# A change to a kernel

A Trainium2 kernel in raw Bass. Each change is traced through the code before it is run; then its result is given, and at the end why.

## The inputs

From the reference program:

~~~python
kernel_name = 'mk_audio_tower_d2_tok_audfeat512_r4_c8bde2'
~~~

The reference program's inputs, by name, type and shape:

~~~text
x: float32 [16, 750, 64]
L0_tok_W: float32 [128, 320]
L0_tok_b: float32 [128]
L0_tok_gamma: float32 [128]
L0_tok_beta: float32 [128]
L0_attn_Wg: float32 [384, 128]
L0_attn_bg: float32 [384]
L0_attn_Wlr: float32 [1, 128]
L0_attn_blr: float32 [1]
L0_attn_Wo: float32 [128, 128]
L0_attn_bo: float32 [128]
L0_ffn_gate_weight: float32 [128, 16]
L0_ffn_w1: float32 [16, 128, 128]
L0_ffn_b1: float32 [16, 128]
L0_ffn_w2: float32 [16, 128, 128]
L0_ffn_b2: float32 [16, 128]
L1_attn_video_embeds: float32 [64, 12, 128]
L1_attn_ln1_g: float32 [128]
L1_attn_ln1_b: float32 [128]
L1_attn_Wq: float32 [128, 128]
L1_attn_bq: float32 [128]
L1_attn_Wk: float32 [128, 128]
L1_attn_bk: float32 [128]
L1_attn_Wv: float32 [128, 128]
L1_attn_bv: float32 [128]
L1_attn_Wo: float32 [128, 128]
L1_attn_bo: float32 [128]
L1_attn_Wl: float32 [128, 128]
L1_attn_bl: float32 [128]
L1_attn_ln2_g: float32 [128]
L1_attn_ln2_b: float32 [128]
L1_attn_ln3_g: float32 [128]
L1_attn_ln3_b: float32 [128]
L1_ffn_gate_w: float32 [128, 8]
L1_ffn_gate_b: float32 [8]
L1_ffn_w1: float32 [8, 128, 256]
L1_ffn_b1: float32 [8, 256]
L1_ffn_w2: float32 [8, 256, 128]
L1_ffn_b2: float32 [8, 128]
~~~

## The kernel

This version passes the check below. Parts that the changes do not touch are left out, as marked.

~~~python
from contextlib import ExitStack
import numpy as np
import concourse.bass as bass
from concourse import mybir
ALU = mybir.AluOpType
ACT = mybir.ActivationFunctionType
F32 = mybir.dt.float32
BF16 = mybir.dt.bfloat16
AX_X = mybir.AxisListType.X
P = 128
B = 16
T_IN = 750
CTX = 5
T = T_IN - CTX + 1
C = 128
NC = 6
LAST = T - (NC - 1) * P
TP = NC * P
NCH = B * NC
PAIRS = B // 2
HALF_T = T // 2
GC = 3
GW = GC * P
LEVELS = (2, 4, 8, 16, 32, 64)
NL = len(LEVELS)
E0 = 16
CAP = T // E0 * 2
E1 = 8
NV = 64
# ... lines 30 to 36 stand in the diff
    pass
def phase_scope(nc):
    stack = ExitStack()
    def sb(name, shape, dt=F32):
        return stack.enter_context(nc.sbuf_tensor(name, shape, dt))
    def sem(name):
        return stack.enter_context(nc.semaphore(name))
    return stack, sb, sem
def conv_phase(nc, k):
    stack, sb, sem = phase_scope(nc)
    with stack:
# ... lines 48 to 59 left out
        with nc.Block() as block:
            @block.sync
            def _(sp):
                for ap, dram in k.first_loads:
                    sp.dma_start(ap, dram).then_inc(w_in, 16)
                for q in range(4):
                    s = slice(q * qb, (q + 1) * qb)
                    sp.dma_start(xw[0:64, s, :], k.xT[:, s, :]).then_inc(x_in[q], 16)
                    sp.dma_start(xw[64:128, s, 0:T_IN - 1], k.xT[:, s, 1:T_IN]).then_inc(x_in[q], 16)
                for ap, dram in k.rest_loads:
                    sp.dma_start(ap, dram).then_inc(rest_in, 16)
# ... lines 71 to 88 left out
            def _(act):
                act.wait_ge(w_in, 16 * len(k.first_loads))
                act.sem_inc(conv_relu, 4)
                with act.Fori(0, PAIRS) as i:
                    for par in range(2):
                        b = i * 2 + par
                        for half in range(2):
                            act.wait_ge(conv_ps, i * 4 + (par * 2 + half + 1))
                            nc.scalar.activation(yT[:, b, half * HALF_T:(half + 1) * HALF_T],
                                                 k.ps[:, par * 2 + half, 0:HALF_T], ACT.Relu,
                                                 bias=k.conv_b[:, 0:1]).then_inc(conv_relu, 1)
# ... lines 100 to 122 left out
        with nc.Block() as block:
            @block.sync
            def _(sp):
                sp.wait_ge(rest_in, 16 * len(k.rest_loads))
            @block.gpsimd
            def _(pool):
                nc.gpsimd.memset(k.h[96:128, :, NC - 1, :], 0.0).then_inc(pads, 1)
            @block.vector
            def _(dve):
                with dve.Fori(0, PAIRS) as i:
                    for par in range(2):
                        b = i * 2 + par
                        dve.wait_ge(tr_ps, i * 2 + (par + 1))
                        nc.vector.tensor_scalar(yn[:, par, 0:T], yT[:, b, :], bsc[:, 2:3], bsc[:, 3:4],
                                                ALU.mult, ALU.add).then_inc(yn_ready, 1)
            @block.tensor
            def _(pe):
                pe.sem_inc(tr_ps, 2)
# ... lines 141 to 150 left out
            def _(act):
                act.sem_inc(h_stored, 2)
                act.wait_ge(pads, 1)
                with act.Fori(0, PAIRS) as i:
                    for par in range(2):
                        b = i * 2 + par
                        act.wait_ge(tr_ps, i * 2 + (par + 3))
                        o = par * 1024
                        nc.scalar.activation(k.h[:, b, 0:NC - 1, :],
# ... lines 160 to 179 stand in the diff
                    ins.then_inc(chain, 1)
                    dve.wait_ge(chain, n[0])
                me, ve, mo, vo = (st[:, :, q] for q in (1, 2, 4, 5))
                link(nc.vector.tensor_tensor(tmp[:, 0, :], me, mo, ALU.add))
                link(nc.vector.tensor_tensor(tmp[:, 1, :], me, mo, ALU.subtract))
                link(nc.vector.tensor_tensor(tmp[:, 2, :], ve, vo, ALU.add))
                link(nc.vector.tensor_scalar(k.mean[:, :], tmp[:, 0, :], 0.5, None, ALU.mult))
# ... lines 187 to 193 left out
                if twice:
# ... lines 195 to 198 left out
                    link(nc.vector.tensor_tensor(k.rstd[:, :], k.rstd[:, :], tmp[:, 0, :], ALU.mult))
                assert var_at == 7
            @block.scalar
            def _(act):
                act.wait_ge(chain, 7)
                nc.scalar.activation(tmp[:, 2, :], tmp[:, 1, :], ACT.Sqrt, bias=k.eps[:, 0:1]).then_inc(rooted, 1)
# ... lines 205 to 243 stand in the diff
        nt = NormTranspose(nc, k, "d_", sb, sem)
        kvl = sb("kvl", [P, 12, 2 * C + 1])
        junk = sb("junk", [P, 12, C])
# ... lines 247 to 257 left out
        S = sb("S", [P, 2, P])
# ... lines 259 to 265 left out
        w_ps, w_ready, x_ps, d_ready, t_ps, dt_ready = (sem(x) for x in ("w_ps", "w_ready", "x_ps", "d_ready", "t_ps", "dt_ready"))
        r_ps, r_ready, u_ps, u_ready, sk_ps, s_ready = (
            sem(x) for x in ("r_ps", "r_ready", "u_ps", "u_ready", "sk_ps", "s_ready"))
        kvs_ready, pt_ps, pt_ready, m_ps, m_ready, bb_ready, y_ps, hb_ready, h_ready = (
# ... lines 270 to 479 left out
def expert_choice_phase(nc, k):
    stack, sb, sem = phase_scope(nc)
    with stack:
        nt = NormTranspose(nc, k, "r_", sb, sem)
# ... lines 484 to 492 left out
        gb = sb("gb", [P, 2, TP])
        lg_ps, chain, expd = (sem(x) for x in ("lg_ps", "sm_chain", "sm_exp"))
        tk = [sem("topk0"), sem("topk1")]
        af_ps, af_ready, g_ready, gt_ps, gt_ready = (
            sem(x) for x in ("af_ps", "af_ready", "g_ready", "gt_ps", "gt_ready"))
        PER = 5
        with nc.Block() as block:
            @block.vector
            def _(dve):
# ... lines 502 to 524 left out
                for r in range(rounds):
                    src = AF if r == 0 else work
# ... lines 527 to 544 left out
            def _(act):
# ... lines 546 to 552 left out
                for hf in range(2):
# ... lines 554 to 557 left out
                    nc.scalar.activation(Gt[0:LAST, NC - 1, hf * P:(hf + 1) * P],
                                         k.psf[0:LAST, o + 5 * P:o + 6 * P], ACT.Copy).then_inc(gt_ready, 1)
                act.wait_ge(gt_ready, 2)
            @block.tensor
            def _(pe):
                with pe.Fori(0, PAIRS) as i:
                    nt.tensor(pe, i)
                    pe.wait_ge(nt.moved, i * 4 + 4)
# ... lines 566 to 570 left out
                pe.wait_ge(chain, PAIRS * PER)
                for hf in range(2):
                    for c in range(NC):
                        n = rows(c)
                        last = nc.tensor.transpose(k.psf[:, hf * 1024 + c * P:hf * 1024 + c * P + n],
                                                   aff[0:n, c, hf * P:(hf + 1) * P], k.ident[0:n, 0:n])
                    last.then_inc(af_ps, 1)
                for hf in range(2):
                    pe.wait_ge(g_ready, hf + 1)
                    for c in range(NC):
                        n = rows(c)
# ... lines 582 to 589 stand in the diff
            @block.tensor
            def _(pe):
                for q in range(2 * NC):
# ... lines 593 to 602 left out
            def _(dve):
                for q in range(2 * NC):
                    hf, c = q // NC, q % NC
                    n = rows(c)
                    dve.wait_ge(b2_ps, q + 1)
                    o = (q % 4) * 1024
                    hh = k.h[0:n, hf * 8:(hf + 1) * 8, c, :]
# ... lines 610 to 669 stand in the diff
                    o = 2048 + (u % 2) * 1024 + c * P
                    for f in range(fh):
# ... lines 672 to 686 stand in the diff
        st = sb("vst", [P, NC, 6])
        mv = sb("vmv", [P, NC, 2])
# ... lines 689 to 693 left out
        stats, rooted, chain, normed = sem("v_stats"), sem("v_root"), sem("v_chain"), sem("v_normed")
        vt_ps, vt_ready, k_ps, v_ps, zero, laid, vd_ready = (
            sem(x) for x in ("vt_ps", "vt_ready", "vk_ps", "vv_ps", "v_zero", "v_laid", "vd_ready"))
        with nc.Block() as block:
            @block.gpsimd
            def _(pool):
                nc.gpsimd.memset(k.Kbd, 0.0).then_inc(zero, 1)
                nc.gpsimd.memset(k.Vbd, 0.0).then_inc(zero, 1)
                pool.wait_ge(vt_ready, 1)
                src = vT[:].rearrange("p (v a) -> p v a", a=NV)
                nc.gpsimd.tensor_copy(vD[:, :, 0, :], src)
                nc.gpsimd.tensor_copy(vD[:, :, 1, :], src).then_inc(vd_ready, 1)
            @block.vector
            def _(dve):
                for c in range(NC):
                    nc.vector.bn_stats(st[:, c, :], k.video[:, c, :]).then_inc(stats, 1)
# ... lines 710 to 736 left out
            def _(act):
                act.wait_ge(stats, 2 * NC)
                nc.scalar.activation(r1[:, :], mv[:, :, 1], ACT.Sqrt, bias=k.eps[:, 0:1]).then_inc(rooted, 1)
                act.wait_ge(vt_ps, 1)
                nc.scalar.activation(vT[:, :], k.psf[:, 0:NC * P], ACT.Identity, scale=k.g1[:, 0:1],
                                     bias=k.b1n[:, 0:1]).then_inc(vt_ready, 1)
# ... lines 743 to 758 left out
def attention_phase(nc, k):
    stack, sb, sem = phase_scope(nc)
    with stack:
        nt = NormTranspose(nc, k, "a_", sb, sem)
        qT = sb("qT", [P, 2, TP])
        nm = sb("nm", [P, 2, P], BF16)
        eb = sb("eb", [P, 3, FR, P])
# ... lines 766 to 768 left out
        den = sb("den", [P, 2, P])
        rd = sb("rd", [P, 2, P])
        aT = sb("aT", [P, 2, P])
        q_ps, q_ready, l_ps, m_ready, shifted, e_ready = (
# ... lines 773 to 823 stand in the diff
                    for j in range(ST):
                        e = eb[:, j % 3]
                        pool.wait_ge(e_ready, i * ST + (j + 1))
                        nc.gpsimd.tensor_tensor(t1[:], e[:, 0:6], e[:, 6:12], ALU.add).then_inc(tree, 1)
                        pool.wait_ge(tree, i * (3 * ST) + (3 * j + 1))
                        nc.gpsimd.tensor_tensor(t2[:], t1[:, 0:3], t1[:, 3:6], ALU.add).then_inc(tree, 1)
                        pool.wait_ge(tree, i * (3 * ST) + (3 * j + 2))
                        nc.gpsimd.tensor_tensor(t3[:], t2[:, 0], t2[:, 1], ALU.add).then_inc(tree, 1)
                        pool.wait_ge(tree, i * (3 * ST) + (3 * j + 3))
# ... lines 833 to 878 stand in the diff
        ol = sb("ol", [P, 4, GC, P])
        oT = sb("oT", [P, 4, GC, P])
        normed, scaled, ready, ot_ps, ot_ready, l_ps, z1, done = (
            sem(x) for x in ("on_normed", "on_scaled", "on_ready", "ot_ps", "ot_ready", "lin_ps", "z1", "z_done"))
        def bc(row):
            return row[:, None, :].to_broadcast([P, GC, P])
        with nc.Block() as block:
            @block.vector
            def _(dve):
                with dve.Fori(0, PAIRS) as i:
                    for g in range(4):
                        for j in range(GC):
                            at = i * (2 * NC) + g * GC + j
# ... lines 892 to 894 left out
                        last.then_inc(normed, 1)
                    for g in range(4):
                        b, c0 = i * 2 + g // 2, (g % 2) * GC
                        dve.wait_ge(l_ps, i * 4 + (g + 1))
# ... lines 899 to 904 left out
            def _(pool):
                with pool.Fori(0, PAIRS) as i:
                    for g in range(4):
                        pool.wait_ge(normed, i * 4 + (g + 1))
                        nc.gpsimd.tensor_tensor(ol[:, g], ol[:, g], bc(k.g2), ALU.mult).then_inc(scaled, 1)
                        pool.wait_ge(scaled, i * 4 + (g + 1))
                        nc.gpsimd.tensor_tensor(ol[:, g], ol[:, g], bc(k.b2n), ALU.add).then_inc(ready, 1)
# ... lines 912 to 926 left out
            def _(act):
                with act.Fori(0, PAIRS) as i:
                    for g in range(4):
                        act.wait_ge(ot_ps, i * 4 + (g + 1))
                        nc.scalar.activation(oT[:, g].rearrange("p c t -> p (c t)"), k.ps[:, g, 0:GW],
                                             ACT.Copy).then_inc(ot_ready, 1)
def attention_add_phase(nc, k):
    stack, sb, sem = phase_scope(nc)
    with stack:
        ol = sb("ol3", [P, 4, GC, P])
        normed, scaled, ready, added = (sem(x) for x in ("an_normed", "an_scaled", "an_ready", "an_added"))
# ... lines 938 to 958 left out
            def _(pool):
                with pool.Fori(0, PAIRS) as i:
                    for g in range(4):
                        pool.wait_ge(normed, i * 4 + (g + 1))
                        nc.gpsimd.tensor_tensor(ol[:, g], ol[:, g], bc(k.g3), ALU.mult).then_inc(scaled, 1)
                        pool.wait_ge(scaled, i * 4 + (g + 1))
                        nc.gpsimd.tensor_tensor(ol[:, g], ol[:, g], bc(k.b3n), ALU.add).then_inc(ready, 1)
def token_choice_phase(nc, k):
    stack, sb, sem = phase_scope(nc)
    with stack:
        nt = NormTranspose(nc, k, "t_", sb, sem)
# ... lines 970 to 977 left out
        rb = sb("rb", [P, 4, TP])
# ... lines 979 to 982 left out
        with nc.Block() as block:
            @block.vector
            def _(dve):
# ... lines 986 to 1000 left out
                for q in range(2):
                    src = lg if q == 0 else l2
# ... lines 1003 to 1022 left out
            def _(act):
                with act.Fori(0, PAIRS) as i:
                    nt.scalar(act, i)
                act.wait_ge(chain, 12)
                nc.scalar.activation(mx[:, 0, :], pm[:], ACT.Exp).then_inc(expd, 1)
                act.wait_ge(wt_ps, 1)
                nc.scalar.activation(wT[:].rearrange("p c t -> p (c t)"), k.psf[:, 0:NC * P], ACT.Copy).then_inc(wt_ready, 1)
                act.wait_ge(wt_ready, 1)
            @block.tensor
            def _(pe):
                with pe.Fori(0, PAIRS) as i:
                    nt.tensor(pe, i)
                    pe.wait_ge(nt.moved, i * 4 + 4)
                    for m in range(12):
                        last = nc.tensor.matmul(k.ps[:, 4, m * E1:(m + 1) * E1],
                                                nt.xT[:, m // NC, (m % NC) * P:(m % NC + 1) * P],
                                                k.gate1[:, :], start=True, stop=True)
                    last.then_inc(lg_ps, 1)
                pe.wait_ge(chain, WT_DONE + 1)
                for c in range(NC):
# ... lines 1043 to 1050 stand in the diff
            @block.tensor
            def _(pe):
                for c in range(NC):
                    n = rows(c)
                    for s in range(4):
                        q = c * 4 + s
                        if q >= 8:
                            pe.wait_ge(b2_added, q - 7)
                        nc.tensor.matmul(k.ps[0:n, q % 8, :], wT[:, c, 0:n],
                                         k.b2_1[:, s * 4:(s + 1) * 4, :].rearrange("p b d -> p (b d)"),
                                         start=True, stop=True).then_inc(b2_ps, 1)
            @block.vector
            def _(dve):
                for c in range(NC):
                    n = rows(c)
                    for s in range(4):
                        q = c * 4 + s
                        dve.wait_ge(b2_ps, q + 1)
                        hh = k.h[0:n, s * 4:(s + 1) * 4, c, :]
                        nc.vector.tensor_tensor(hh, hh, k.ps[0:n, q % 8, :].rearrange("p (b d) -> p b d", d=C),
                                                ALU.add).then_inc(b2_added, 1)
            @block.sync
            def _(sp):
                for c in range(NC):
                    sp.wait_ge(b2_added, 4 * (c + 1))
                    store_chunk(sp, k, c).then_inc(stored, 16)
                sp.wait_ge(stored, 16 * NC)
# ... lines 1078 to 1082 left out
def audio_tower(nc, a, out):
    k = Ctx()
    with ExitStack() as ctx:
        def sb(name, shape, dt=F32):
            return ctx.enter_context(nc.sbuf_tensor(name, shape, dt))
        k.out = out
        k.xT = a["xT"]
        k.ps = ctx.enter_context(nc.psum_tensor("banks", [P, 8, 512], F32))[:]
        k.psf = k.ps.rearrange("p b n -> p (b n)")
# ... lines 1092 to 1097 stand in the diff
        first, rest = [], []
        def load(name, shape, dram, group=rest, dt=F32):
            t = sb(name, shape, dt)
            group.append((t[:], dram))
# ... lines 1102 to 1106 left out
        def col(name, src, group=rest):
            return load(name, [P, 1], a[src].rearrange("(p a) -> p a", a=1), group)
        def row(name, src, lo=0, n=C):
# ... lines 1110 to 1113 left out
        k.ident = load("ident", [P, P], a["ident"], first)
# ... lines 1115 to 1130 left out
        k.w1_0 = load("w1_0", [P, E0, P], a["L0_ffn_w1"].rearrange("e d f -> d e f"))
        k.w2_0 = load("w2_0", [P, E0, C], a["L0_ffn_w2"].rearrange("e f d -> f e d"))
        k.b1_0 = load("b1_0", [P, E0], a["L0_ffn_b1T"])
# ... lines 1134 to 1136 left out
        k.wq = load("wq", [P, C], a["L1_attn_WqT"])
        k.wk = load("wk", [P, C], a["L1_attn_WkT"])
        k.wv = load("wv", [P, C], a["L1_attn_WvT"])
        k.wo1 = load("wo1", [P, C], a["L1_attn_WoT"])
        k.wl = load("wl", [P, C], a["L1_attn_WlT"])
        k.g1 = col("g1", "L1_attn_ln1_g")
        k.b1n = col("b1n", "L1_attn_ln1_b")
        k.bq = col("bq", "L1_attn_bq")
        k.bk = col("bk", "L1_attn_bk")
        k.bv = row("bv", "L1_attn_bv")
        k.bo1 = row("bo1", "L1_attn_bo")
# ... lines 1148 to 1154 left out
        k.w1_1 = load("w1_1", [P, 2 * E1, P], a["L1_ffn_w1T"])
        k.w2_1 = load("w2_1", [P, 2 * E1, C], a["L1_ffn_w2"].rearrange("e (f p) d -> p (e f) d", p=P))
        k.b1_1 = load("b1_1", [P, 2 * E1], a["L1_ffn_b1T"])
        k.first_loads, k.rest_loads = first, rest
        conv_phase(nc, k)
        k.identb = sb("identb", [P, P], BF16)
# ... lines 1161 to 1164 left out
        if DEBUG_STOP >= 2:
            norm_phase(nc, k, "n1", k.h)
            expert_choice_phase(nc, k)
        if DEBUG_STOP >= 3:
            norm_phase(nc, k, "n2", k.h, twice=True)
            with ExitStack() as att:
                k.big = att.enter_context(nc.sbuf_tensor("o_all", [P, B, NC, C], F32))
# ... lines 1172 to 1178 stand in the diff
        if DEBUG_STOP >= 4:
            norm_phase(nc, k, "n5", k.h)
            token_choice_phase(nc, k)
# ... lines 1182 to 1185 left out
                def _(sp):
                    for c in range(NC):
                        store_chunk(sp, k, c).then_inc(stored, 16)
                    sp.wait_ge(stored, 16 * NC)
# ... lines 1190 to 1193 left out
        def _(pool):
            nc.gpsimd.tensor_copy(k.identb[:, :], k.ident[:, :])
            nc.gpsimd.memset(k.b2_0[:], 0.0).then_inc(zeroed, 1)
            nc.gpsimd.memset(k.b2_1[:], 0.0).then_inc(zeroed, 1)
        @block.sync
        def _(sp):
            sp.wait_ge(zeroed, 2)
            for b in range(8):
                sp.dma_start(k.b2_0[b * E0:(b + 1) * E0, b, :], a["L0_ffn_b2"]).then_inc(b2_in, 16)
            for b in range(B):
                sp.dma_start(k.b2_1[b * E1:(b + 1) * E1, b, :], a["L1_ffn_b2"]).then_inc(b2_in, 16)
            sp.wait_ge(b2_in, 16 * (8 + B))
# ... lines 1206 to 1254 left out
~~~

## The check

Each version is built for the chip and then run in the instruction-level simulator with its race detector on. The run must end, and the outputs must be finite and agree with the reference within bounds. A version can fail by a data race, a semaphore race, a deadlock, NaN or inf, wrong values, a read of memory that it has not written, or a refusal by the build. The simulator fills memory that was never written with NaN and refuses most reads of bytes that still belong to an earlier tile.

## Change 1, to the kernel above

~~~diff
--- before.py
+++ after.py
@@ -30,7 +30,7 @@
 FR = 12
 NFREE = (384, T - 384)
 EPS = 1e-5
-DEBUG_STOP = 4
+DEBUG_STOP = 99
 def rows(c):
     return P if c < NC - 1 else LAST
 class Ctx:
@@ -160,20 +160,21 @@
                                              k.psf[:, o:o + 5 * P].rearrange("p (c d) -> p c d", d=P), ACT.Copy)
                         nc.scalar.activation(k.h[0:LAST, b, NC - 1, :],
                                              k.psf[0:LAST, o + 5 * P:o + 6 * P], ACT.Copy).then_inc(h_stored, 1)
-def norm_phase(nc, k, tag, src, twice=False):
+def norm_phase(nc, k, tag, src, twice=False, counted=False):
     stack, sb, sem = phase_scope(nc)
     with stack:
-        st = sb(tag + "st", [P, NCH, 6])
+        st = k.st
         tmp = sb(tag + "tmp", [P, 4, NCH])
         seen, chain, rooted = sem(tag + "seen"), sem(tag + "chain"), sem(tag + "rooted")
         with nc.Block() as block:
             @block.vector
             def _(dve):
-                with dve.Fori(0, B) as b:
-                    for c in range(NC):
-                        last = nc.vector.bn_stats(st[:, b * NC + c, :], src[:, b, c, :])
-                    last.then_inc(seen, 1)
-                dve.wait_ge(seen, B)
+                if not counted:
+                    with dve.Fori(0, B) as b:
+                        for c in range(NC):
+                            last = nc.vector.bn_stats(st[:, b * NC + c, :], src[:, b, c, :])
+                        last.then_inc(seen, 1)
+                    dve.wait_ge(seen, B)
                 n = [0]
                 def link(ins):
                     n[0] += 1
@@ -205,39 +206,47 @@
                 if twice:
                     act.wait_ge(chain, 10)
                     nc.scalar.activation(tmp[:, 2, :], tmp[:, 3, :], ACT.Sqrt, bias=k.eps[:, 0:1]).then_inc(rooted, 1)
+def over_pairs(eng, body):
+    with eng.Fori(0, PAIRS - 1) as i:
+        body(i, False)
+    body(PAIRS - 1, True)
 class NormTranspose:
     def __init__(self, nc, k, tag, sb, sem):
         self.nc, self.k = nc, k
-        self.base = 0
         self.xl = sb(tag + "xl", [P, 4, GC, P])
         self.xT = sb(tag + "xT", [P, 2, TP])
         self.normed, self.turned, self.moved = sem(tag + "normed"), sem(tag + "turned"), sem(tag + "moved")
+    def norm(self, i, g, src):
+        for j in range(GC):
+            c = (g % 2) * GC + j
+            at = i * (2 * NC) + ((g // 2) * NC + c)
+            last = self.nc.vector.tensor_scalar(
+                self.xl[:, g, j, :], src[:, i * 2 + g // 2, c, :], self.k.mean[:, bass.ds(at, 1)],
+                self.k.rstd[:, bass.ds(at, 1)], ALU.subtract, ALU.mult)
+        last.then_inc(self.normed, 1)
     def vector(self, dve, i, src):
         for g in range(4):
-            b = i * 2 + g // 2
-            for j in range(GC):
-                c = (g % 2) * GC + j
-                at = i * (2 * NC) + ((g // 2) * NC + c)
-                last = self.nc.vector.tensor_scalar(
-                    self.xl[:, g, j, :], src[:, b, c, :], self.k.mean[:, bass.ds(at, 1)],
-                    self.k.rstd[:, bass.ds(at, 1)], ALU.subtract, ALU.mult)
-            last.then_inc(self.normed, 1)
+            self.norm(i, g, src)
+    def turn(self, pe, i, g, bank):
+        pe.wait_ge(self.normed, i * 4 + (g + 1))
+        for j in range(GC):
+            last = self.nc.tensor.transpose(self.k.ps[:, bank, j * P:(j + 1) * P], self.xl[:, g, j, :],
+                                            self.k.ident[:, :])
+        last.then_inc(self.turned, 1)
     def tensor(self, pe, i):
         for g in range(4):
-            pe.wait_ge(self.normed, i * 4 + (self.base + g + 1))
-            for j in range(GC):
-                last = self.nc.tensor.transpose(self.k.ps[:, g, j * P:(j + 1) * P], self.xl[:, g, j, :],
-                                                self.k.ident[:, :])
-            last.then_inc(self.turned, 1)
-    def scalar(self, act, i, scale=None, bias=None):
+            self.turn(pe, i, g, g)
+    def move(self, act, i, g, bank, scale=None, bias=None):
+        act.wait_ge(self.turned, i * 4 + (g + 1))
+        out = self.xT[:, g // 2, (g % 2) * GW:(g % 2 + 1) * GW]
+        if scale is None:
+            ins = self.nc.scalar.activation(out, self.k.ps[:, bank, 0:GW], ACT.Copy)
+        else:
+            ins = self.nc.scalar.activation(out, self.k.ps[:, bank, 0:GW], ACT.Identity, scale=scale, bias=bias)
+        ins.then_inc(self.moved, 1)
+    def scalar(self, act, i):
         for g in range(4):
-            act.wait_ge(self.turned, i * 4 + (self.base + g + 1))
-            out = self.xT[:, g // 2, (g % 2) * GW:(g % 2 + 1) * GW]
-            if scale is None:
-                ins = self.nc.scalar.activation(out, self.k.ps[:, g, 0:GW], ACT.Copy)
-            else:
-                ins = self.nc.scalar.activation(out, self.k.ps[:, g, 0:GW], ACT.Identity, scale=scale, bias=bias)
-            ins.then_inc(self.moved, 1)
+            self.move(act, i, g, g)
 def delta_phase(nc, k):
     stack, sb, sem = phase_scope(nc)
     with stack:
@@ -582,8 +591,7 @@
                         last = nc.tensor.transpose(k.psf[0:n, 2048 + hf * 1024 + c * P:2048 + hf * 1024 + (c + 1) * P],
                                                    G[:, hf, c * P:c * P + n], k.ident[:, :])
                     last.then_inc(gt_ps, 1)
-        nt.base = 4 * PAIRS
-        expert_block(nc, k, "e0_", sem, nt, gb, E0, 1, ACT.Gelu_apprx_tanh, k.w1_0, k.b1_0, k.w2_0,
+        expert_block(nc, k, "e0_", sb, sem, nt, gb, E0, 1, ACT.Gelu_apprx_tanh, k.w1_0, k.b1_0, k.w2_0,
                      lambda i, c, par, e, n: Gt[0:n, c, bass.ds(i * (2 * E0) + par * E0 + e, 1)])
         b2_ps, b2_added = sem("b2_ps"), sem("b2_added")
         with nc.Block() as block:
@@ -610,60 +618,117 @@
                     nc.vector.tensor_tensor(hh, hh, k.psf[0:n, o:o + 1024].rearrange("p (b d) -> p b d", d=C),
                                             ALU.add).then_inc(b2_added, 1)
                 dve.wait_ge(b2_added, 2 * NC)
-def expert_block(nc, k, tag, sem, nt, gb, experts, fh, func, w1, b1, w2, gate):
-    h_ps, g_ready, o_ps, added = sem(tag + "h_ps"), sem(tag + "g_ready"), sem(tag + "o_ps"), sem(tag + "added")
+def expert_block(nc, k, tag, sb, sem, nt, gb, experts, fh, func, w1, b1, w2, gate):
+    F32R = mybir.dt.float32r
+    w1h = sb(tag + "w1h", [P, experts * fh, P], F32R)
+    w1l = sb(tag + "w1l", [P, experts * fh, P], F32R)
+    xh = sb(tag + "xh", [P, 4, GW], F32R)
+    xlo = sb(tag + "xlo", [P, 4, GW], F32R)
+    w_split, normed, full, free = sem(tag + "w_split"), sem(tag + "normed"), sem(tag + "full"), sem(tag + "free")
+    split, o_ps, added = sem(tag + "split"), sem(tag + "o_ps"), sem(tag + "added")
     U = 2 * experts
     HP = 2 * fh
-    nb = 4 // HP
-    def piece(u, x):
-        f, s = x // 2, x % 2
-        return f, s * 384, NFREE[s], (u % nb) * HP + x
+    PIECES = U * HP + 4
+    slots = {2: 2, 3: 3, experts + 2: 0, experts + 3: 1}
+    def pieces(last):
+        out, n = [], 2
+        for u in range(U):
+            if u in slots and not (last and slots[u] < 2):
+                out.append((n, "turn", slots[u], u))
+                n += 1
+            for x in range(HP):
+                out.append((n, "hidden", u, x))
+                n += 1
+        assert last or n == PIECES + 2
+        return out
+    def at(i, n):
+        return i * PIECES + n
     with nc.Block() as block:
         @block.vector
         def _(dve):
             dve.sem_inc(added, 2)
-            with dve.Fori(0, PAIRS) as i:
-                nt.vector(dve, i, k.h)
+            def norm(i, g):
+                for j in range(GC):
+                    c = (g % 2) * GC + j
+                    col = i * (2 * NC) + ((g // 2) * NC + c)
+                    last = nc.vector.tensor_scalar(
+                        nt.xl[:, g, j, :], k.h[:, i * 2 + g // 2, c, :], k.mean[:, bass.ds(col, 1)],
+                        k.rstd[:, bass.ds(col, 1)], ALU.subtract, ALU.mult)
+                last.then_inc(normed, 1)
+            def body(i, last_pair):
+                for g in (2, 3):
+                    norm(i, g)
                 for u in range(U):
                     par, e = u // experts, u % experts
                     b = i * 2 + par
+                    if u == experts and not last_pair:
+                        for g in (0, 1):
+                            norm(i + 1, g)
                     dve.wait_ge(o_ps, i * U + (u + 3))
                     if u % experts:
                         dve.wait_ge(added, i * U + (u + 2))
-                    if u == 0:
-                        dve.wait_ge(nt.normed, i * 4 + (nt.base + 4))
+                    else:
+                        dve.wait_ge(normed, i * 4 + (par * 2 + 2))
                     for c in range(NC):
                         n = rows(c)
+                        o = 2048 + (u % 2) * 1024 + c * P
                         last = nc.vector.scalar_tensor_tensor(
-                            out=k.h[0:n, b, c, :], in0=k.psf[0:n, 2048 + (u % 2) * 1024 + c * P:2048 + (u % 2) * 1024 + (c + 1) * P],
+                            out=k.h[0:n, b, c, :], in0=k.psf[0:n, o:o + P],
                             scalar=gate(i, c, par, e, n), in1=k.h[0:n, b, c, :], op0=ALU.mult, op1=ALU.add)
                     last.then_inc(added, 1)
+            norm(0, 0)
+            norm(0, 1)
+            over_pairs(dve, body)
+            dve.wait_ge(added, PAIRS * U + 2)
+        @block.gpsimd
+        def _(pool):
+            nc.gpsimd.tensor_copy(w1h[:], w1[:]).then_inc(w_split, 1)
+            pool.wait_ge(w_split, 1)
+            nc.gpsimd.tensor_tensor(w1l[:], w1[:], w1h[:].bitcast(F32), ALU.subtract).then_inc(w_split, 1)
+            def halve(i, g, count):
+                x = nt.xT[:, g // 2, (g % 2) * GW:(g % 2 + 1) * GW]
+                pool.wait_ge(free, count)
+                nc.gpsimd.tensor_tensor(xlo[:, g], x, xh[:, g].bitcast(F32), ALU.subtract).then_inc(split, 1)
+            halve(0, 0, 1 + 4)
+            halve(0, 1, 2 + 4)
+            def body(i, last_pair):
+                for n, kind, g, _ in pieces(last_pair):
+                    if kind == "turn":
+                        halve(i if g >= 2 else i + 1, g, at(i, n + 1 + 4))
+            over_pairs(pool, body)
         @block.scalar
         def _(act):
-            act.sem_inc(g_ready, 4)
-            with act.Fori(0, PAIRS) as i:
-                nt.scalar(act, i)
-                for u in range(U):
-                    e = u % experts
-                    act.wait_ge(o_ps, i * U + (u + 1))
-                    for x in range(HP):
-                        f, c0, n, bank = piece(u, x)
-                        act.wait_ge(h_ps, i * (U * HP) + (u * HP + x + 1))
-                        out = gb[:, (u % 2) * fh + f, c0:c0 + n]
-                        nc.scalar.activation(out, k.ps[:, bank, 0:n], func,
-                                             bias=b1[:, e * fh + f:e * fh + f + 1]).then_inc(g_ready, 1)
+            act.sem_inc(free, 4)
+            def move(g, bank):
+                nc.scalar.activation(nt.xT[:, g // 2, (g % 2) * GW:(g % 2 + 1) * GW], k.ps[:, bank, 0:GW], ACT.Copy)
+                nc.scalar.activation(xh[:, g], k.ps[:, bank, 0:GW], ACT.Copy).then_inc(free, 1)
+            for g in range(2):
+                act.wait_ge(full, g + 1)
+                move(g, g)
+            def body(i, last_pair):
+                for n, kind, q, x in pieces(last_pair):
+                    act.wait_ge(full, at(i, n + 1))
+                    if kind == "turn":
+                        move(q, n % 4)
+                        continue
+                    u, e = q, q % experts
+                    if x == 0:
+                        act.wait_ge(o_ps, i * U + (u + 1))
+                    f, s = x // 2, x % 2
+                    nc.scalar.activation(gb[:, (u % 2) * fh + f, s * 384:s * 384 + NFREE[s]],
+                                         k.ps[:, n % 4, 0:NFREE[s]], func,
+                                         bias=b1[:, e * fh + f:e * fh + f + 1]).then_inc(free, 1)
+            over_pairs(act, body)
         @block.tensor
         def _(pe):
-            def hidden(i, u):
-                par, e = u // experts, u % experts
-                for x in range(HP):
-                    f, c0, n, bank = piece(u, x)
-                    pe.wait_ge(g_ready, i * (U * HP) + (u * HP + x + 1))
-                    nc.tensor.matmul(k.ps[:, bank, 0:n], w1[:, e * fh + f, :], nt.xT[:, par, c0:c0 + n],
-                                     start=True, stop=True).then_inc(h_ps, 1)
-            def output(i, u):
+            def turn(i, g, bank):
+                pe.wait_ge(normed, i * 4 + (g + 1))
+                for j in range(GC):
+                    last = nc.tensor.transpose(k.ps[:, bank, j * P:(j + 1) * P], nt.xl[:, g, j, :], k.ident[:, :])
+                last.then_inc(full, 1)
+            def output(i, u, count):
                 e = u % experts
-                pe.wait_ge(g_ready, i * (U * HP) + ((u + 1) * HP + 4))
+                pe.wait_ge(free, count)
                 pe.wait_ge(added, i * U + (u + 1))
                 for c in range(NC):
                     n = rows(c)
@@ -672,15 +737,32 @@
                         last = nc.tensor.matmul(k.psf[0:n, o:o + P], gb[:, (u % 2) * fh + f, c * P:c * P + n],
                                                 w2[:, e * fh + f, :], start=(f == 0), stop=(f == fh - 1))
                 last.then_inc(o_ps, 1)
+            def body(i, last_pair):
+                done = {}
+                for n, kind, q, x in pieces(last_pair):
+                    pe.wait_ge(free, at(i, n + 1))
+                    if kind == "turn":
+                        turn(i if q >= 2 else i + 1, q, n % 4)
+                        continue
+                    u, e, par = q, q % experts, q // experts
+                    f, s = x // 2, x % 2
+                    g, w = par * 2 + s, NFREE[s]
+                    if e == 0 and f == 0:
+                        pe.wait_ge(split, i * 4 + (g + 1))
+                    ps = k.ps[:, n % 4, 0:w]
+                    nc.tensor.matmul(ps, w1h[:, e * fh + f, :], xh[:, g, 0:w], start=True, stop=False)
+                    nc.tensor.matmul(ps, w1h[:, e * fh + f, :], xlo[:, g, 0:w], start=False, stop=False)
+                    nc.tensor.matmul(ps, w1l[:, e * fh + f, :], xh[:, g, 0:w],
+                                     start=False, stop=True).then_inc(full, 1)
+                    done[u] = n + 1 + 4
+                    if x == HP - 1 and u:
+                        output(i, u - 1, at(i, done[u - 1]))
+                output(i, U - 1, at(i, done[U - 1]))
             pe.sem_inc(o_ps, 2)
-            with pe.Fori(0, PAIRS) as i:
-                nt.tensor(pe, i)
-                pe.wait_ge(nt.moved, i * 4 + (nt.base + 4))
-                for u in range(U):
-                    hidden(i, u)
-                    if u:
-                        output(i, u - 1)
-                output(i, U - 1)
+            turn(0, 0, 0)
+            turn(0, 1, 1)
+            pe.wait_ge(w_split, 2)
+            over_pairs(pe, body)
 def video_phase(nc, k):
     stack, sb, sem = phase_scope(nc)
     with stack:
@@ -773,51 +855,82 @@
             sem(x) for x in ("q_ps", "q_ready", "l_ps", "nm_ready", "shifted", "e_ready"))
         tree, summed, rd_ready, w_ready, a_ps, a_ready, o_ps, o_ready = (
             sem(x) for x in ("tree", "summed", "rd_ready", "aw_ready", "a_ps", "a_ready", "ao_ps", "ao_ready"))
+        counted = sem("ao_counted")
         ST = 2 * NC
+        slots = {1: 2, 3: 3, NC + 1: 0, NC + 3: 1}
+        big = k.big[:].rearrange("p b c d -> p (b c) d")
         def lbanks(j):
             o = 3 * (j % 2) * 512
             return k.psf[:, o:o + FR * P].rearrange("p (v t) -> p v t", t=P)
+        def slot(i, j, last_pair):
+            g = slots.get(j)
+            if g is None or (g < 2 and last_pair):
+                return None
+            return (i, g) if g >= 2 else (i + 1, g)
+        def over_steps(eng, step):
+            for j in range(ST):
+                step(0, j, j, False)
+            with eng.Fori(1, PAIRS - 1) as i:
+                for j in range(ST):
+                    step(i, j, ST, False)
+            for j in range(ST + 3):
+                step(PAIRS - 1, j, ST, True)
         with nc.Block() as block:
             @block.vector
             def _(dve):
-                with dve.Fori(0, PAIRS) as i:
-                    nt.vector(dve, i, k.h)
-                    for g in range(4):
-                        dve.wait_ge(q_ps, i * 4 + (g + 1))
-                        nc.vector.tensor_scalar(qT[:, g // 2, (g % 2) * GW:(g % 2 + 1) * GW], k.ps[:, 4 + g, 0:GW],
-                                                k.bq[:, 0:1], 0.125, ALU.add, ALU.mult).then_inc(q_ready, 1)
-                    for j in range(ST + 3):
-                        if j < ST:
-                            dve.wait_ge(l_ps, i * ST + (j + 1))
-                            nc.vector.tensor_reduce(nm[:, j % 2, :], lbanks(j).rearrange("p v t -> p t v"), AX_X,
-                                                    ALU.max, negate=True).then_inc(m_ready, 1)
-                        if 1 <= j <= ST:
-                            w = j - 1
-                            dve.wait_ge(summed, i * ST + (w + 1))
-                            nc.vector.reciprocal(rd[:, w % 2, :], den[:, w % 2, :]).then_inc(rd_ready, 1)
-                            dve.wait_ge(rd_ready, i * ST + (w + 1))
-                            nc.vector.tensor_tensor(eb[:, w % 3], eb[:, w % 3],
-                                                    rd[:, w % 2, None, :].to_broadcast([P, FR, P]),
-                                                    ALU.mult).then_inc(w_ready, 1)
-                        if j >= 3:
-                            o = j - 3
-                            dve.wait_ge(o_ps, i * ST + (o + 1))
-                            nc.vector.tensor_tensor(k.big[:, i * 2 + o // NC, o % NC, :],
-                                                    k.ps[:, 7, (o % 2) * P:(o % 2 + 1) * P], k.bo1[:, :],
-                                                    ALU.add).then_inc(o_ready, 1)
+                def query(i, g, bank):
+                    dve.wait_ge(q_ps, i * 4 + (g + 1))
+                    nc.vector.tensor_scalar(qT[:, g // 2, (g % 2) * GW:(g % 2 + 1) * GW], k.ps[:, bank, 0:GW],
+                                            k.bq[:, 0:1], 0.125, ALU.add, ALU.mult).then_inc(q_ready, 1)
+                def step(i, j, past, last_pair):
+                    if j < ST:
+                        dve.wait_ge(l_ps, i * ST + (j + 1))
+                        nc.vector.tensor_reduce(nm[:, j % 2, :], lbanks(j).rearrange("p v t -> p t v"), AX_X,
+                                                ALU.max, negate=True).then_inc(m_ready, 1)
+                    before = slot(i, j - 1, last_pair)
+                    if before:
+                        query(before[0], before[1], 7)
+                    nxt = slot(i, j + 1, last_pair)
+                    if nxt:
+                        nt.norm(nxt[0], nxt[1], k.h)
+                    if past >= 1 and j <= ST:
+                        w = j - 1
+                        dve.wait_ge(summed, i * ST + (w + 1))
+                        nc.vector.reciprocal(rd[:, w % 2, :], den[:, w % 2, :]).then_inc(rd_ready, 1)
+                        dve.wait_ge(rd_ready, i * ST + (w + 1))
+                        nc.vector.tensor_tensor(eb[:, w % 3], eb[:, w % 3],
+                                                rd[:, w % 2, None, :].to_broadcast([P, FR, P]),
+                                                ALU.mult).then_inc(w_ready, 1)
+                    if past >= 3:
+                        dve.wait_ge(o_ps, i * ST + (j - 3 + 1))
+                        nc.vector.tensor_tensor(big[:, i * ST + (j - 3), :], k.ps[:, 7, 0:P], k.bo1[:, :],
+                                                ALU.add).then_inc(o_ready, 1)
+                    if past >= 4:
+                        dve.wait_ge(o_ready, i * ST + (j - 4 + 1))
+                        nc.vector.bn_stats(k.st[:, i * ST + (j - 4), :], big[:, i * ST + (j - 4), :]).then_inc(counted, 1)
+                for g in range(2):
+                    nt.norm(0, g, k.h)
+                for g in range(2):
+                    query(0, g, 4 + g)
+                over_steps(dve, step)
+                dve.wait_ge(o_ready, NCH)
+                nc.vector.bn_stats(k.st[:, NCH - 1, :], big[:, NCH - 1, :]).then_inc(counted, 1)
+                dve.wait_ge(counted, NCH)
             @block.scalar
             def _(act):
-                with act.Fori(0, PAIRS) as i:
-                    nt.scalar(act, i, k.g1[:, 0:1], k.b1n[:, 0:1])
-                    for j in range(ST + 2):
-                        if j >= 2:
-                            a = j - 2
-                            act.wait_ge(a_ps, i * ST + (a + 1))
-                            nc.scalar.activation(aT[:, a % 2, :], k.ps[:, 6, (a % 2) * P:(a % 2 + 1) * P],
-                                                 ACT.Copy).then_inc(a_ready, 1)
-                        if j < ST:
-                            act.wait_ge(shifted, i * ST + (j + 1))
-                            nc.scalar.activation(eb[:, j % 3], lbanks(j), ACT.Exp).then_inc(e_ready, 1)
+                def step(i, j, past, last_pair):
+                    now = slot(i, j, last_pair)
+                    if now:
+                        nt.move(act, now[0], now[1], 7, k.g1[:, 0:1], k.b1n[:, 0:1])
+                    if past >= 2 and j < ST + 2:
+                        act.wait_ge(a_ps, i * ST + (j - 2 + 1))
+                        nc.scalar.activation(aT[:, j % 2, :], k.ps[:, 6, 0:P], ACT.Copy).then_inc(a_ready, 1)
+                    if j < ST:
+                        act.wait_ge(shifted, i * ST + (j + 1))
+                        nc.scalar.activation(eb[:, j % 3], lbanks(j), ACT.Exp).then_inc(e_ready, 1)
+                for g in range(2):
+                    nt.move(act, 0, g, 6 + g, k.g1[:, 0:1], k.b1n[:, 0:1])
+                over_steps(act, step)
             @block.gpsimd
             def _(pool):
                 with pool.Fori(0, PAIRS) as i:
@@ -833,46 +946,66 @@
                         nc.gpsimd.tensor_tensor(den[:, j % 2, :], t3[:], t2[:, 2], ALU.add).then_inc(summed, 1)
             @block.tensor
             def _(pe):
-                with pe.Fori(0, PAIRS) as i:
-                    nt.tensor(pe, i)
-                    for g in range(4):
-                        pe.wait_ge(nt.moved, i * 4 + (g + 1))
-                        nc.tensor.matmul(k.ps[:, 4 + g, 0:GW], k.wq[:, :], nt.xT[:, g // 2, (g % 2) * GW:(g % 2 + 1) * GW],
-                                         start=True, stop=True).then_inc(q_ps, 1)
-                    pe.wait_ge(q_ready, i * 4 + 4)
-                    for j in range(ST + 3):
-                        if j < ST:
-                            if j >= 2:
-                                pe.wait_ge(e_ready, i * ST + (j - 1))
-                            for v in range(FR):
-                                last = nc.tensor.matmul(lbanks(j)[:, v, :], k.Kbd[:, v, :],
-                                                        qT[:, j // NC, (j % NC) * P:(j % NC + 1) * P],
-                                                        start=(v % 4 == 0), stop=True, skip_group_check=True)
-                            last.then_inc(l_ps, 1)
-                        if 2 <= j < ST + 2:
-                            a = j - 2
-                            pe.wait_ge(w_ready, i * ST + (a + 1))
-                            if a:
-                                pe.wait_ge(a_ready, i * ST + a)
-                            for v in range(FR):
-                                last = nc.tensor.matmul(k.ps[:, 6, (a % 2) * P:(a % 2 + 1) * P], k.Vbd[:, v, :],
-                                                        eb[:, a % 3, v, :], start=(v == 0), stop=(v == FR - 1))
-                            last.then_inc(a_ps, 1)
-                        if j >= 3:
-                            o = j - 3
-                            pe.wait_ge(a_ready, i * ST + (o + 1))
-                            if o:
-                                pe.wait_ge(o_ready, i * ST + o)
-                            nc.tensor.matmul(k.ps[:, 7, (o % 2) * P:(o % 2 + 1) * P], aT[:, o % 2, :], k.wo1[:, :],
-                                             start=True, stop=True).then_inc(o_ps, 1)
-                        if j < ST:
-                            pe.wait_ge(m_ready, i * ST + (j + 1))
-                            for s in range(3):
-                                last = nc.tensor.matmul(
-                                    lbanks(j)[:, s * 4:(s + 1) * 4, :], k.identb[:, :],
-                                    nm[:, j % 2, None, :].to_broadcast([P, 4, P]), start=False, stop=True,
-                                    skip_group_check=True)
-                            last.then_inc(shifted, 1)
+                def query(i, g, bank):
+                    pe.wait_ge(nt.moved, i * 4 + (g + 1))
+                    nc.tensor.matmul(k.ps[:, bank, 0:GW], k.wq[:, :], nt.xT[:, g // 2, (g % 2) * GW:(g % 2 + 1) * GW],
+                                     start=True, stop=True).then_inc(q_ps, 1)
+                def step(i, j, past, last_pair):
+                    now, before = slot(i, j, last_pair), slot(i, j - 1, last_pair)
+                    if j < ST:
+                        if j % NC == 0:
+                            pe.wait_ge(q_ready, i * 4 + (2 + 2 * (j // NC)))
+                        if past >= 2:
+                            pe.wait_ge(e_ready, i * ST + (j - 1))
+                        for v in range(FR):
+                            last = nc.tensor.matmul(lbanks(j)[:, v, :], k.Kbd[:, v, :],
+                                                    qT[:, j // NC, (j % NC) * P:(j % NC + 1) * P],
+                                                    start=(v % 4 == 0), stop=True, skip_group_check=True)
+                        last.then_inc(l_ps, 1)
+                    if now or before:
+                        if past >= 4:
+                            pe.wait_ge(o_ready, i * ST + (j - 3))
+                    if now:
+                        if past < 4 and j > 1:
+                            pe.wait_ge(q_ready, now[0] * 4 + now[1])
+                        nt.turn(pe, now[0], now[1], 7)
+                    if before:
+                        query(before[0], before[1], 7)
+                    if past >= 2 and j < ST + 2:
+                        a = j - 2
+                        pe.wait_ge(w_ready, i * ST + (a + 1))
+                        if past >= 3:
+                            pe.wait_ge(a_ready, i * ST + a)
+                        for v in range(FR):
+                            last = nc.tensor.matmul(k.ps[:, 6, 0:P], k.Vbd[:, v, :],
+                                                    eb[:, a % 3, v, :], start=(v == 0), stop=(v == FR - 1))
+                        last.then_inc(a_ps, 1)
+                    if past >= 3:
+                        o = j - 3
+                        pe.wait_ge(a_ready, i * ST + (o + 1))
+                        if past >= 4:
+                            pe.wait_ge(o_ready, i * ST + o)
+                        else:
+                            pe.wait_ge(q_ready, 3)
+                        if now:
+                            pe.wait_ge(nt.moved, now[0] * 4 + (now[1] + 1))
+                        if before:
+                            pe.wait_ge(q_ready, before[0] * 4 + (before[1] + 1))
+                        nc.tensor.matmul(k.ps[:, 7, 0:P], aT[:, o % 2, :], k.wo1[:, :],
+                                         start=True, stop=True).then_inc(o_ps, 1)
+                    if j < ST:
+                        pe.wait_ge(m_ready, i * ST + (j + 1))
+                        for s in range(3):
+                            last = nc.tensor.matmul(
+                                lbanks(j)[:, s * 4:(s + 1) * 4, :], k.identb[:, :],
+                                nm[:, j % 2, None, :].to_broadcast([P, 4, P]), start=False, stop=True,
+                                skip_group_check=True)
+                        last.then_inc(shifted, 1)
+                for g in range(2):
+                    nt.turn(pe, 0, g, 6 + g)
+                for g in range(2):
+                    query(0, g, 4 + g)
+                over_steps(pe, step)
 def attention_out_phase(nc, k):
     stack, sb, sem = phase_scope(nc)
     with stack:
@@ -1043,8 +1176,7 @@
                     last = nc.tensor.transpose(k.psf[:, c * P:(c + 1) * P], wt[:, c].rearrange("p b e -> p (b e)"),
                                                k.ident[:, :])
                 last.then_inc(wt_ps, 1)
-        nt.base = 4 * PAIRS
-        expert_block(nc, k, "e1_", sem, nt, rb, E1, 2, ACT.Relu, k.w1_1, k.b1_1, k.w2_1,
+        expert_block(nc, k, "e1_", sb, sem, nt, rb, E1, 2, ACT.Relu, k.w1_1, k.b1_1, k.w2_1,
                      lambda i, c, par, e, n: by_chunk_flat(wt)[0:n, bass.ds(i * (2 * E1) + (c * B * E1 + par * E1 + e), 1)])
         b2_ps, b2_added, stored = sem("b2b_ps"), sem("b2b_added"), sem("stored")
         with nc.Block() as block:
@@ -1092,6 +1224,7 @@
         k.h = sb("h", [P, B, NC, C])
         k.mean = sb("mean", [P, NCH])
         k.rstd = sb("rstd", [P, NCH])
+        k.st = sb("st", [P, NCH, 6])
         k.eps = sb("eps", [P, 1])
         k.w_in = ctx.enter_context(nc.semaphore("w_in"))
         k.rest_in = ctx.enter_context(nc.semaphore("rest_in"))
@@ -1172,7 +1305,7 @@
                 k.Kbd, k.Vbd = k.w1_0[:, 0:FR, :], k.w2_0[:, 0:FR, :]
                 video_phase(nc, k)
                 attention_phase(nc, k)
-                norm_phase(nc, k, "n3", k.big)
+                norm_phase(nc, k, "n3", k.big, counted=True)
                 attention_out_phase(nc, k)
                 norm_phase(nc, k, "n4", k.big)
                 attention_add_phase(nc, k)
~~~

### Trace

1. Hunks, in order.
 - `DEBUG_STOP` goes from 4 to 99.
 - `norm_phase` uses the persistent `k.st`, and with `counted` skips its bn_stats.
 - `over_pairs` is added, and `NormTranspose` is split into `norm`, `turn` and `move`; `base` and the scale arguments of `scalar` go.
 - Both callers of `expert_block` pass `sb`.
 - `expert_block` is rewritten: F32R high/low halves `w1h`, `w1l`, `xh`, `xlo`; a four-bank ring (banks 0-3) counted by `full` and `free`; new sems `w_split`, `normed`, `split`.
 - `attention_phase` runs pairs back to back; bank 7 now holds transposes, queries and outputs, and bank 6 the a-product; stats go to `k.st` with `counted`.
 - `k.st` is allocated, and n3 is called with `counted=True`.

2. `DEBUG_STOP`: the printed tests are `>= 2`, `>= 3`, `>= 4`. All hold for 99 as for 4.

3. Ring arithmetic. U is 32 with HP 2 (e0), or 16 with HP 4 (e1), so `PIECES = U * HP + 4` is 68 in both. A pair has 64 hidden pieces and 4 turns, numbered 2..69, and the assert `n == PIECES + 2` holds. 68 is a multiple of 4, so `n % 4` agrees with the global piece number in every pair. PE waits `free >= n+1`; with 4 preset, that means piece n-4 was drained. Piece 2 needs 3 and 4 is there; piece 4 needs 5, the drain of piece 0. `full` after piece n is n+1, the value ACT awaits. The last pair drops two turns but numbers contiguously on all three engines.

4. Can ACT release xT and xh early? `move` issues the xT copy, then the xh copy with `.then_inc(free, 1)`. The Trainium skill's PSUM page calls the ScalarE queue strict FIFO, and both copies are on that engine. Pool's `halve` waits `at(i, n + 1 + 4)`, exactly the drain of that turn. The first waits are 5 and 6, the preset plus one and two moves.

5. Do the halves survive until read? `xh[:,0]` of pair i is read by matmuls up to u = experts-1, and the next turn of g 0 comes at u = experts+2 on the same PE queue. The skill states that matmuls complete in program order, so the `full` ACT waits on covers those reads. Pool's read of xT and xh for g 0 ended before `pe.wait_ge(split, i * 4 + (g + 1))` at u=0, also ahead of that turn. Groups 2 and 3 are read through u=U-1 and turned again at u=2, 3 of the next pair. The xlo write follows the move, hence the turn. Split counts rise 0,1,2,3 per pair, as PE expects.

6. Weights. `w1h` is copied with an increment, Pool waits for 1, and the subtraction increments to 2. PE waits for 2 before the first hidden matmul. Both operands of each matmul are F32R, written as F32R by ACT or Pool; Pool touches SBUF only. Widths are 384 and 362, inside one bank. The three products are one accumulation group, start only on the first and stop on the third. The missing low-times-low term is a tiny error.

7. DVE in `expert_block`. `o_ps` is preset to 2, so output u gives u+3, the value waited for. `added` is preset to 2: PE's u+1 means update u-2 has drained, and DVE's u+2 means update u-1 is complete. At u=0 and u=experts the `added` wait is replaced by `normed`, but there the batch is a new one. At u=0, 4i+2 covers groups 0 and 1 of batch 2i; at u=experts, 4i+4 covers 2i+1. Does `norm(i + 1, 0)` overwrite xl too early? DVE has by then waited for output experts-1, long after PE's turn of (i,0). For groups 2,3 it has waited for output U-1 of the previous pair.

8. Could PE and DVE block each other? `turn(i+1,0)` at u=experts+2 needs DVE to reach u=experts, which needs output experts-1, issued after hidden(experts). That is before the turn. ACT at u needs output u-2, issued after hidden(u-1). In e1 four pieces fill the ring, and the first piece of u+1 needs ACT at u, whose output is already issued. At the pair's end `output(i, U - 1)` is issued before the next body. No cycle.

9. Attention indices. Pair 0 passes `past=j`; pairs 1..6 run 12 steps; pair 7 runs 15. At pair i, j=0: w=-1 gives eb slot 2, and 12i-1 mod 3 is 2; a=-2 gives slot 1, as 12i-2 does; o=-3 gives aT slot 1, as 12i-3 does. The aT write `j % 2` equals the parity of j-2. The bn_stats rows are 0..7 in pair 0, 8..79 in the middle, 80..94 in pair 7, then 95: 96 counts, matching `dve.wait_ge(counted, NCH)`.

10. Bank 7, pair 0. The initial turn (0,1) goes there and is moved; query 1 waits moved 2. At j=1, turn (0,2) follows that wait. At j=2, the query waits moved 3. At j=3, PE waits q_ready 3 before turn (0,3), then moved 4 before output 0. At j=4 it waits o_ready 1, then queries, then q_ready 4 before output 1. At j=7 it waits o_ready 4, so output 3 of j=6 is read; then moved 5 before output 4. Middle pair, j=1: o_ready 12i-2 covers output 12i-3 from j=0, then moved 4i+3. Last pair, j=12..14: no slots, and `o_ready >= i*ST+o` remains. No reader and writer meet in the bank.

11. Other banks. Queries 0 and 1 use banks 4 and 5, which `lbanks(1)` overwrites; PE's wait `q_ready >= 2` at j=0 precedes it. Bank 6 had turn (0,0), moved before query 0; each later a-product waits `a_ready` of the previous one. Logit banks wait `e_ready` of j-2, now also across pairs (12i-1 at j=0).

12. Buffers across pairs. qT half 0 is rewritten at DVE step 8, after `l_ps` for j=8, so readers j=0..5 are done; half 1 at step 2 of the next pair, after `l_ps` there. eb[j%3] is rewritten by ACT after a_ps of j-2, past j-3's reader. den[j%2]: Pool's e_ready j follows m_ready j, issued on DVE after the reciprocal of j-2. norm at step j feeds the turn at j+1 and precedes DVE's summed and o_ps waits, and ACT moves before its other waits, so no cycle appears.

13. n3 reads `k.st` from attention; rows are `(b c)` as before, complete by the counted wait. `k.mean` is still n2's while attention normalises. `Kbd` aliases `w1_0` only after e0 has consumed it.

14. Left open: whether left-out delta lines pass scale to `nt.scalar`, whose arguments are gone, cannot be seen; the printed token-choice call is `nt.scalar(act, i)`. Expert scratch grows by 28672 bytes per partition, and the persistent `k.st` takes 2304; the total cannot be formed because many allocations are omitted.

15. Forecast: no printed line yields a fault. The riskiest new access is the output matmul into shared bank 7, closed by `pe.wait_ge(nt.moved, ...)`, `pe.wait_ge(q_ready, ...)` and `o_ready` ahead of it. Remaining doubt lies with space and builder rules on F32R. A pass is expected.

Verdict before the run: it passes the check (chance of passing: 77 in 100).

### Result

The version passed the check.

## Why change 1 passed

A near version failed with a data race:

~~~text
PsumBankConflict: PSUM bank conflict (core 0): PE WRITE(banks) and the earlier DVE READ(banks) both use PSUM bank 7, partitions 0-31, and nothing orders them: the earlier instruction is DVE instruction #3208 and engine PE is only synchronized with DVE instructions through #3207.
[cut]
~~~

From that version to this one (the hunks that bear on the fault; one other is left out):

~~~diff
--- before.py
+++ after.py
@@ -858,5 +858,5 @@
         counted = sem("ao_counted")
         ST = 2 * NC
-        slots = {1: 2, 2: 3, NC + 1: 0, NC + 2: 1}
+        slots = {1: 2, 3: 3, NC + 1: 0, NC + 3: 1}
         big = k.big[:].rearrange("p b c d -> p (b c) d")
         def lbanks(j):
@@ -888,4 +888,7 @@
                         nc.vector.tensor_reduce(nm[:, j % 2, :], lbanks(j).rearrange("p v t -> p t v"), AX_X,
                                                 ALU.max, negate=True).then_inc(m_ready, 1)
+                    before = slot(i, j - 1, last_pair)
+                    if before:
+                        query(before[0], before[1], 7)
                     nxt = slot(i, j + 1, last_pair)
                     if nxt:
@@ -899,7 +902,4 @@
                                                 rd[:, w % 2, None, :].to_broadcast([P, FR, P]),
                                                 ALU.mult).then_inc(w_ready, 1)
-                    now = slot(i, j, last_pair)
-                    if now:
-                        query(now[0], now[1], 7)
                     if past >= 3:
                         dve.wait_ge(o_ps, i * ST + (j - 3 + 1))
@@ -952,10 +952,5 @@
                                      start=True, stop=True).then_inc(q_ps, 1)
                 def step(i, j, past, last_pair):
-                    now = slot(i, j, last_pair)
-                    if now:
-                        if past >= 4:
-                            pe.wait_ge(o_ready, i * ST + (j - 3))
-                        pe.wait_ge(q_ready, now[0] * 4 + now[1])
-                        nt.turn(pe, now[0], now[1], 7)
+                    now, before = slot(i, j, last_pair), slot(i, j - 1, last_pair)
                     if j < ST:
                         if j % NC == 0:
@@ -968,6 +963,13 @@
                                                     start=(v % 4 == 0), stop=True, skip_group_check=True)
                         last.then_inc(l_ps, 1)
+                    if now or before:
+                        if past >= 4:
+                            pe.wait_ge(o_ready, i * ST + (j - 3))
                     if now:
-                        query(now[0], now[1], 7)
+                        if past < 4 and j > 1:
+                            pe.wait_ge(q_ready, now[0] * 4 + now[1])
+                        nt.turn(pe, now[0], now[1], 7)
+                    if before:
+                        query(before[0], before[1], 7)
                     if past >= 2 and j < ST + 2:
                         a = j - 2
@@ -984,6 +986,10 @@
                         if past >= 4:
                             pe.wait_ge(o_ready, i * ST + o)
+                        else:
+                            pe.wait_ge(q_ready, 3)
                         if now:
-                            pe.wait_ge(q_ready, now[0] * 4 + (now[1] + 1))
+                            pe.wait_ge(nt.moved, now[0] * 4 + (now[1] + 1))
+                        if before:
+                            pe.wait_ge(q_ready, before[0] * 4 + (before[1] + 1))
                         nc.tensor.matmul(k.ps[:, 7, 0:P], aT[:, o % 2, :], k.wo1[:, :],
                                          start=True, stop=True).then_inc(o_ps, 1)
~~~

The tightest place is bank 7 in pair 0. In its steps 0 to 3 `past` is below 4, so no `o_ready` wait yet stands between DVE's query read and PE's next write.

The near version had slots `1: 2, 2: 3`, and DVE ran its query after the multiply that increments `w_ready`. At j=2 the query of group 3 therefore follows multiply w=1. At j=3 PE's a-product a=1 waits `w_ready` 2, which is that multiply. Output 0 then writes bank 7 with no slot at j=3 and, at `past` 3, no `o_ready` wait. Nothing covers the query. Likely #3208 is that query and #3207 the multiply; the message gives engines and bank but not the code lines.

Here group 3 sits at j=3. DVE queries group 2 at step 2, and PE waits `pe.wait_ge(q_ready, now[0] * 4 + now[1])`, value 3, before turning group 3. The later `pe.wait_ge(q_ready, 3)` repeats that value before output 0, and `nt.moved` 4 covers ACT's read. At j=4 `q_ready` 4 precedes output 1.

The message requires order. The PSUM page says two engines must not touch one bank and quadrant at once. Whether the near version's accesses would overlap on a chip is not run.

The trace in hindsight. The forecast was right. Step 10 decided it: it walks bank 7 through pair 0 and names `q_ready` 3 before turn (0,3), `moved` 4 before output 0, and `q_ready` 4 before output 1. The near version lacked such order before output 0. Recounted: 68 pieces in every pair but the last, which has 66, 96 statistics rows, and 28672 and 2304 bytes agree. The pass settles for the checker the doubts of steps 14 and 15: space, the F32R operands, and the unseen delta lines. Those rested on left-out lines or builder rules. It settles nothing about the chip.

To carry over. When a software pipeline reuses one PSUM bank for several purposes, walk the first trips where the steady-state waits are still switched off. For each write, check that a wait covers the last read by another engine, not merely the instruction issued just before that read.
